# A change to a kernel

A Trainium2 kernel in Tile for eight cores. Each change is traced through the code before it is run; then its result is given, and at the end why.

## The reference

~~~python
import numpy as np
import jax
import jax.numpy as jnp
def _softmax(x, axis=-1):
    return jax.nn.softmax(x, axis=axis)
def _gelu(x):
    return jax.nn.gelu(x, approximate=True)
def _silu(x):
    return jax.nn.silu(x)
def _sigmoid(x):
    return jax.nn.sigmoid(x)
def _layernorm(x, axis=-1, eps=1e-05):
    m = jnp.mean(x, axis=axis, keepdims=True)
    v = jnp.var(x, axis=axis, keepdims=True)
    return (x - m) / jnp.sqrt(v + eps)
def _scatter_add(tgt, idx, src, axis=0):
    return tgt.at[idx].add(src)
def _segment_sum(src, seg, n):
    return jax.ops.segment_sum(src, seg, n)
kernel_name = 'mk_adj_resnorm_d2_adj_r2_215f1f'
def setup_float32(seed: int=0):
    np.random.seed(seed)
    _w = jnp.asarray
    def _rec_inputs():
        import jax
        import jax.numpy as jnp
        _gk = jax.random.key(0)
        x = -0.000929 + 1 * jax.random.normal(jax.random.fold_in(_gk, 1), (4096, 128), jnp.float32)
        _w = (1.0 + jnp.arange(4096, dtype=jnp.float32)) ** (-0.5)
        _w = _w / _w.mean()
        _pij = jnp.clip(0.000488281 * _w[:, None] * _w[None, :], 0.0, 1.0)
        _a = jax.random.uniform(jax.random.fold_in(_gk, 2), (4096, 4096)) < _pij
        _a = jnp.logical_or(_a, jnp.eye(4096, dtype=bool))
        _af = _a.astype(jnp.float32)
        adj = _af
        return (x, adj)
    x, adj = _rec_inputs()
    def _L0_gnn_setup():
        import jax, jax.numpy as jnp
        import numpy as np
        N = 4096
        D = 128
        EDGE_P = 0.005
        key = jax.random.key(0)
        kx, ka, kb = jax.random.split(key, 3)
        x = jax.random.normal(kx, (N, D), dtype=jnp.float32)
        adj = (jax.random.uniform(ka, (N, N)) < EDGE_P).astype(jnp.float32)
        adj = jnp.maximum(adj, jnp.eye(N, dtype=jnp.float32))
        beta = jax.random.uniform(kb, (1,), dtype=jnp.float32)
        return {'x': x, 'adj': adj, 'beta': beta}
    _L0_gnn_all = _L0_gnn_setup()
    _L0_gnn_in = {k: v for k, v in _L0_gnn_all.items() if k in ('beta',)}
    del _L0_gnn_all
    def _L1_gnn_setup():
        import jax, jax.numpy as jnp
        import numpy as np
        N = 5000
        IN_C = 128
        OUT_C = 128
        key = jax.random.key(0)
        k1, k2, k3 = jax.random.split(key, 3)
        x = jax.random.normal(k1, (N, IN_C), dtype=jnp.float32)
        edge_index = jax.random.uniform(k2, (N, N), dtype=jnp.float32)
        limit = float(np.sqrt(6.0 / (IN_C + OUT_C)))
        weight = jax.random.uniform(k3, (IN_C, OUT_C), dtype=jnp.float32, minval=-limit, maxval=limit)
        return {'x': x, 'edge_index': edge_index, 'weight': weight}
    _L1_gnn_all = _L1_gnn_setup()
    _L1_gnn_in = {k: v for k, v in _L1_gnn_all.items() if k in ('weight',)}
    del _L1_gnn_all
    return {'x': x, 'adj': adj, 'L0_gnn_beta': _L0_gnn_in['beta'], 'L1_gnn_weight': _L1_gnn_in['weight']}
def reference_float32(x, adj, L0_gnn_beta, L1_gnn_weight):
    import jax
    import jax.numpy as jnp
    def _L0_gnn_ref(x, adj, beta):
        import jax, jax.numpy as jnp
        import numpy as np
        N = 4096
        D = 128
        EDGE_P = 0.005
        norm2 = jnp.linalg.norm(x, axis=1, keepdims=True)
        cos = beta[0] * (x @ x.T) / (norm2 @ norm2.T + 1e-07)
        masked = cos + (1.0 - adj) * -1000000000.0
        P = jax.nn.softmax(masked, axis=1)
        return P @ x
    def _L1_gnn_ref(x, edge_index, weight):
        import jax, jax.numpy as jnp
        import numpy as np
        N = 5000
        IN_C = 128
        OUT_C = 128
        support = jnp.matmul(x, weight)
        output = jnp.matmul(edge_index, support)
        return output
    x = _layernorm(x + _L0_gnn_ref(x, adj, L0_gnn_beta), axis=-1)
    x = _layernorm(x + _L1_gnn_ref(x, adj, L1_gnn_weight), axis=-1)
    return x
_drawn_inputs = setup_float32
def setup_float32(seed=0):
    import zlib
    import numpy as np
    out = dict(_drawn_inputs(seed))
    spreads = {}
    factors = {}
    for name, (base, spread) in spreads.items():
        noise = np.random.default_rng([zlib.crc32(name.encode()), seed]).standard_normal(out[name].shape)
        drawn = base * np.exp(spread * noise) if base else spread * noise
        out[name] = jnp.asarray(drawn.astype(out[name].dtype))
    for name, factor in factors.items():
        out[name] = (out[name] * factor).astype(out[name].dtype)
    return out
def setup_inputs():
    return {k: jnp.asarray(v).astype(jnp.bfloat16) for k, v in setup_float32(0).items()}
def reference(**inputs):
    out = reference_float32(**{k: v.astype(jnp.float32) for k, v in inputs.items()})
    return jax.tree.map(lambda v: v.astype(jnp.bfloat16), out)
~~~

## The kernel

This version passes the check below.

~~~python
from contextlib import ExitStack
from concourse import bass, mybir
from concourse.libnrt import PhysicalAddress, get_dma_mask_from_physical, logical_to_physical_core_id
from concourse.masks import make_identity
N, D, NC, P = 4096, 128, 8, 128
R = N // NC
NB = R // P
NT = N // P
BETA_FAR = 0x4181
F32 = mybir.dt.float32
BF = mybir.dt.bfloat16
ALU = mybir.AluOpType
ACT = mybir.ActivationFunctionType
ENG = mybir.EngineType
AX = mybir.AxisListType.X
def physical(arm, logical):
    core = logical_to_physical_core_id(logical, arm.node_id_4, trn_type="TRN2")
    return PhysicalAddress.from_phys(core, node_id=arm.node_id_4)
def engines_to(src, dst):
    return get_dma_mask_from_physical(src.phys, dst.phys)
def input_shard_spec():
    mesh = ("core_a", "core_b", "hbm")
    return {"x": (mesh, None), "adj": (mesh, None)}
def true_max_attention(tc, work, ps_s, ps_t, ident, x_aug, x_own, adjT, beta_t, keep):
    nc = tc.nc
    xs = work.tile([P, NT, D], BF, name="sl_xs", tag="sl_xs", bufs=1)
    xrT = work.tile([P, N], BF, name="sl_xrT", tag="sl_xrT", bufs=1)
    njb = work.tile([P, N], F32, name="sl_njb", tag="sl_njb", bufs=1)
    lg = work.tile([P, N], F32, name="sl_lg", tag="sl_lg", bufs=1)
    eb = work.tile([P, N], BF, name="sl_eb", tag="sl_eb", bufs=1)
    ownT = work.tile([P, P], BF, name="sl_ownT", tag="sl_ownT", bufs=1)
    ones = work.tile([P, P], F32, name="sl_ones", tag="sl_ones", bufs=1)
    betaf = work.tile([P, 1], F32, name="sl_beta", tag="sl_beta", bufs=1)
    length = work.tile([P, 1], F32, name="sl_len", tag="sl_len", bufs=1)
    ss = work.tile([P, 1], F32, name="sl_ss", tag="sl_ss", bufs=1)
    sq = work.tile([P, D], F32, name="sl_sq", tag="sl_sq", bufs=1)
    dg = work.tile([P, P], F32, name="sl_dg", tag="sl_dg", bufs=1)
    dn = work.tile([P, R], F32, name="sl_dn", tag="sl_dn", bufs=1)
    mk = work.tile([P, R], F32, name="sl_mk", tag="sl_mk", bufs=1)
    et = work.tile([P, P], BF, name="sl_et", tag="sl_et", bufs=1)
    acc = work.tile([P, D], F32, name="sl_acc", tag="sl_acc", bufs=1)
    pt = ps_t.tile([P, NB, P], BF, name="sl_pt", tag="pt")
    pf = ps_t.tile([P, P], F32, name="sl_pf", tag="pt")
    ps = ps_s.tile([P, R], F32, name="sl_s", tag="s")
    nc.vector.tensor_copy(betaf[:], beta_t[:])
    nc.vector.memset(ones[:], 1.0)
    nc.vector.tensor_copy(xs[:].rearrange("p (c b) d -> p b c d", b=NB), x_aug[:, :, :, 0:D])
    def rows(tile, k, n=D):
        return tile[:, bass.ds(k, 1), 0:n].rearrange("p a d -> p (a d)")
    def measure(src):
        nc.vector.tensor_mul(sq[:], src, src)
        nc.vector.reduce_sum(ss[:], sq[:], axis=AX)
        nc.vector.tensor_scalar_add(ss[:], ss[:], 1e-30)
        nc.scalar.activation(ss[:], ss[:], ACT.Ln)
        nc.scalar.activation(length[:], ss[:], ACT.Exp, scale=0.5)
    def turned(dst, src):
        nc.tensor.transpose(pt[:, 0, :], src, ident[:])
        nc.vector.tensor_copy(dst, pt[:, 0, :])
    with tc.For_i(0, NT) as t:
        measure(rows(xs, t))
        turned(xrT[:, bass.ds(t * P, P)], rows(xs, t))
        nc.vector.tensor_scalar_mul(dg[:], ident[:], length[:])
        nc.tensor.matmul(pf[:], lhsT=ones[:], rhs=dg[:], start=True, stop=True)
        nc.vector.tensor_copy(njb[:, bass.ds(t * P, P)], pf[:])
    with tc.For_i(0, NB) as b:
        measure(rows(x_own, b))
        turned(ownT[:], rows(x_own, b))
        with tc.For_i(0, NC) as c:
            q = bass.ds(c * R, R)
            nc.tensor.matmul(ps[:], lhsT=ownT[:], rhs=xrT[:, q], start=True, stop=True)
            nc.vector.tensor_scalar(
                out=dn[:], in0=njb[:, q], scalar1=length[:], scalar2=1e-7, op0=ALU.mult, op1=ALU.add
            )
            nc.vector.reciprocal(dn[:], dn[:])
            nc.vector.scalar_tensor_tensor(
                out=lg[:, q], in0=ps[:], scalar=betaf[:], in1=dn[:], op0=ALU.mult, op1=ALU.mult
            )
            for k in range(NB):
                src = adjT[:, bass.ds(c * NB + k, 1), bass.ds(b * P, P)].rearrange("p a d -> p (a d)")
                nc.tensor.transpose(pt[:, k, :], src, ident[:])
            nc.vector.tensor_scalar(
                out=mk[:], in0=pt[:].rearrange("p a b -> p (a b)"), scalar1=1.0, scalar2=1e9,
                op0=ALU.subtract, op1=ALU.mult,
            )
            nc.vector.tensor_add(lg[:, q], lg[:, q], mk[:])
        nc.vector.reduce_max(ss[:], lg[:], axis=AX)
        nc.vector.tensor_scalar_mul(ss[:], ss[:], -1.0)
        nc.scalar.activation(eb[:], lg[:], ACT.Exp, bias=ss[:], scale=1.0, accum_out=length[:])
        nc.vector.reciprocal(length[:], length[:])
        nc.vector.memset(acc[:], 0.0)
        with tc.For_i(0, NT) as t:
            turned(et[:], eb[:, bass.ds(t * P, P)])
            nc.tensor.matmul(pf[:], lhsT=et[:], rhs=rows(xs, t), start=True, stop=True)
            nc.vector.tensor_add(acc[:], acc[:], pf[:])
        nc.vector.scalar_tensor_tensor(
            out=rows(x_own, b), in0=acc[:], scalar=length[:], in1=rows(x_own, b), op0=ALU.mult, op1=ALU.add
        )
    nc.vector.memset(keep[:], 0.0)
    nc.vector.memset(x_aug[:, :, :, D : D + 1], 2.0**100)
def kernel(tc, ins, outs):
    nc = tc.nc
    x, adj, beta, w = ins["x"], ins["adj"], ins["L0_gnn_beta"], ins["L1_gnn_weight"]
    out = outs[0]
    groups = [list(range(NC))]
    with ExitStack() as st:
        const = st.enter_context(tc.sbuf_pool(name="const", bufs=1))
        big = st.enter_context(tc.sbuf_pool(name="big", bufs=1))
        work = st.enter_context(tc.sbuf_pool(name="work", bufs=2))
        small = st.enter_context(tc.sbuf_pool(name="small", bufs=4))
        dram = st.enter_context(tc.tile_pool(name="dram", bufs=1, space=bass.MemoryType.DRAM))
        ps_s = st.enter_context(tc.psum_pool(name="ps_s", bufs=2))
        ps_u = st.enter_context(tc.psum_pool(name="ps_u", bufs=1))
        ps_t = st.enter_context(tc.psum_pool(name="ps_t", bufs=2))
        st.enter_context(
            tc.manual_schedule(engines={ENG.PE, ENG.Activation, ENG.DVE, ENG.Pool, ENG.SP})
        )
        nc.scalar.preload_act_table_set("natural_log_exp_and_others")
        x_aug = big.tile([P, NB, NC, 130], BF, name="x_aug")
        adjT = big.tile([P, NT, R], BF, name="adjT")
        x_own = big.tile([P, NB, 130], BF, name="x_own")
        beta_t = const.tile([P, 1], BF, name="beta_t")
        w_t = const.tile([P, D], BF, name="w_t")
        nc.sync.dma_start(out=x_own[:, :, 0:D], in_=x[:, :].rearrange("(b p) d -> p b d", p=P))
        nc.sync.dma_start(out=beta_t[:], in_=beta[None, :].to_broadcast([P, 1]))
        nc.sync.dma_start(out=w_t[:], in_=w[:, :])
        junk = const.tile([P, 512], BF, name="junk")
        nc.vector.memset(junk[:], 0.0)
        eps7 = const.tile([P, 1], F32, name="eps7")
        nc.gpsimd.memset(eps7[:], 1e-7)
        eps5 = const.tile([P, 1], F32, name="eps5")
        nc.gpsimd.memset(eps5[:], 1e-5)
        keep = const.tile([P, 1], F32, name="keep")
        nc.gpsimd.memset(keep[:], 1.0)
        nc.gpsimd.memset(x_own[:, :, D:130], 1.0)
        ident = const.tile([P, P], BF, name="ident")
        make_identity(nc, ident[:])
        ss = const.tile([P, NB], F32, name="ss")
        ro = const.tile([P, NB], F32, name="ro")
        r_all = const.tile([P, NC, NB], F32, name="r_all")
        sqo = work.tile([P, NB, D], BF, name="sqo", tag="sqo", bufs=1)
        sqa = work.tile([P, NB, D], BF, name="sqa", tag="sqa", bufs=1)
        xno = big.tile([P, NB, D], BF, name="xno")
        xn = [big.tile([P, NB, D], BF, name=f"xn{c}") for c in range(NC)]
        def rsqrt(out_ap, in_ap, eps, nm, n):
            ln = small.tile([P, n], F32, name=f"ln{nm}", tag=f"ln{n}")
            nc.scalar.activation(ln[:], in_ap, ACT.Ln, bias=eps[:], scale=1.0)
            nc.scalar.activation(out_ap, ln[:], ACT.Exp, scale=-0.5)
        with tc.collective(replica_groups=groups, shared_outs=[x_aug[:], r_all[:]], sems=NB + 1) as c0:
            def spread_x(b):
                return c0.remote_dma_broadcast_einops(
                    x_aug[:, b], x_own[:, b], remote_sem=c0.sems[b], repeat="R p f -> S p R f"
                )
            got = [spread_x(0), spread_x(1)]
            bits = nc.values_load(beta.bitcast(mybir.dt.uint16)[None, :])
            warm = ps_s.tile([P, 2, R], F32, name="warm", tag="s")
            for k in range(7):
                nc.tensor.matmul(warm[:, 0, :], lhsT=junk[:, 0:P], rhs=junk[:], start=True, stop=True)
            nc.vector.tensor_mul(sqo[:, 0:2, :], x_own[:, 0:2, 0:D], x_own[:, 0:2, 0:D])
            nc.vector.tensor_reduce(ss[:, 0:2], sqo[:, 0:2, :], axis=AX, op=ALU.add)
            for b in range(2, NB):
                nc.scalar.activation(sqa[:, b, :], x_own[:, b, 0:D], ACT.Square, accum_out=ss[:, b : b + 1])
            rsqrt(ro[:], ss[:], eps7, "own", NB)
            inc0 = c0.remote_dma_broadcast_einops(r_all[:], ro[:], remote_sem=c0.sems[NB], repeat="R p f -> S p R f")
            got += [spread_x(2), spread_x(3)]
            for b in (0, 1):
                nc.vector.tensor_scalar_mul(xno[:, b, :], x_own[:, b, 0:D], ro[:, b : b + 1])
            for b in (2, 3):
                nc.scalar.activation(xno[:, b, :], x_own[:, b, 0:D], ACT.Copy, scale=ro[:, b : b + 1])
            c0.wait_inc(c0.sems[NB], inc0, acquire=[r_all[:]])
            for b in range(NB):
                c0.wait_inc(c0.sems[b], got[b], acquire=[x_aug[:, b]])
        for h in range(2):
            for q in range(2):
                nc.sync.dma_start_transpose(
                    out=adjT[:, 16 * q : 16 * q + 16, 256 * h : 256 * h + 256],
                    in_=adj[256 * h : 256 * h + 256, 2048 * q : 2048 * q + 2048],
                )
        with tc.If((bits & 0x7FFF) >= BETA_FAR, preferred_fallthrough_block=True):
            true_max_attention(tc, work, ps_s, ps_t, ident, x_aug, x_own, adjT, beta_t, keep)
        betaf = const.tile([P, 1], F32, name="betaf")
        negbias = const.tile([P, 1], F32, name="negbias")
        xT = [big.tile([P, NB, P], BF, name=f"xT{c}") for c in range(NC)]
        xiT = const.tile([P, R], BF, name="xiT")
        pto = ps_t.tile([P, NB, P], BF, name="pto", tag="pt")
        def quad(g):
            return (slice(2 * g, 2 * g + 2), slice(0, 2)) if g < 2 else (slice(0, NB), slice(g, g + 1))
        def tiles(g):
            bs, cs = quad(g)
            return [(b, c) for b in range(bs.start, bs.stop) for c in range(cs.start, cs.stop)]
        def by_quad(ap, g):
            return ap.rearrange("p (b c) d -> p b c d", c=2 if g < 2 else 1)
        def scale(g, eng):
            bs, cs = quad(g)
            nb, ncc = bs.stop - bs.start, cs.stop - cs.start
            eng.tensor_tensor(
                out=by_quad(xn[g][:], g), in0=x_aug[:, bs, cs, 0:D],
                in1=r_all[:, cs, bs].rearrange("p c b -> p b c").unsqueeze(3).to_broadcast([P, nb, ncc, D]),
                op=ALU.mult,
            )
        pt = {}
        def turn_x(c):
            pt[c] = ps_t.tile([P, NB, P], BF, name=f"pt{c}", tag="pt")
            for b in range(NB):
                nc.tensor.transpose(pt[c][:, b, :], xn[c][:, b, :], ident[:])
        def take_x(c):
            nc.vector.tensor_copy(xT[c][:], pt[c][:])
        nc.vector.tensor_mul(betaf[:], beta_t[:], keep[:])
        nc.vector.scalar_tensor_tensor(
            out=negbias[:], in0=betaf[:], scalar=-1.0, in1=betaf[:], op0=ALU.mult, op1=ALU.min
        )
        for b in range(NB):
            nc.tensor.transpose(pto[:, b, :], xno[:, b, :], ident[:])
        nc.scalar.activation(xiT[:], pto[:].rearrange("p a b -> p (a b)"), ACT.Copy, scale=betaf[:])
        scale(0, nc.vector)
        turn_x(0)
        take_x(0)
        warm2 = ps_s.tile([P, 2, R], F32, name="warm2", tag="s")
        for k in range(2):
            nc.tensor.matmul(warm2[:, 0, :], lhsT=junk[:, 0:P], rhs=junk[:], start=True, stop=True)
        E, s_t = {}, {}
        def scores(n):
            h, c = n // NC, n % NC
            s_t[n] = ps_s.tile([P, NB, 2 * P], F32, name=f"s{n}", tag="s")
            for b in range(NB):
                nc.tensor.matmul(
                    s_t[n][:, b, :], lhsT=xT[c][:, b, :], rhs=xiT[:, h * 256 : h * 256 + 256], start=True, stop=True
                )
        def expo(n):
            E[n] = work.tile([P, NB, 2 * P], BF, name=f"e{n}", tag="e", bufs=10)
            nc.scalar.activation(E[n][:], s_t[n][:], ACT.Exp, bias=negbias[:], scale=1.0)
        def mask(n, eng=nc.vector):
            h, g = n // NC, n % NC
            bs, cs = quad(g)
            of = adjT[:].rearrange("p (c b) i -> p b c i", b=NB)[:, bs, cs, h * 256 : h * 256 + 256]
            v = by_quad(E[n][:], g)
            eng.tensor_mul(v, v, of)
        u = {}
        def sums(b):
            return u[b // 2][:, b, :] if b < 2 else u[b - 1][:]
        def values(n, k):
            h, g = n // NC, n % NC
            for t, (b, c) in enumerate(tiles(g)):
                nc.tensor.matmul(
                    sums(2 * h + k), lhsT=E[n][:, t, k * P : (k + 1) * P], rhs=x_aug[:, b, c, 0 : D + 1],
                    start=(g == 0 and t == 0 and (h == 1 or k == 0)), stop=(g == NC - 1 and t == NB - 1),
                    skip_group_check=True,
                )
        y_bf = [big.tile([P, D], BF, name=f"y_bf{b}") for b in range(NB)]
        y_all = [big.tile([P, NC, D], BF, name=f"y_all{b}") for b in range(NB)]
        z_bf = [big.tile([P, D], BF, name=f"z_bf{i}") for i in range(NB)]
        z_all = [dram.tile([NC, P, D], BF, name=f"z_all{i}", addr_space="Local") for i in range(NB)]
        def moments(h_ap, nm):
            stats = small.tile([P, 6], F32, name=f"st{nm}", tag="st")
            nc.vector.bn_stats(out=stats[:], in_=h_ap)
            mv = small.tile([P, 2], F32, name=f"mv{nm}", tag="mv")
            nc.vector.bn_aggr(out=mv[:], in_=stats[:])
            return mv
        def inv_std(mv, nm):
            rs = small.tile([P, 1], F32, name=f"rs{nm}", tag="rs")
            rsqrt(rs[:], mv[:, 1:2], eps5, nm, 1)
            return rs
        hm, mv, rd, rs, st6, lnv = {}, {}, {}, {}, {}, {}
        def divide(b):
            rd[b] = small.tile([P, 1], F32, name=f"rd{b}", tag="rd")
            nc.vector.reciprocal(rd[b][:], sums(b)[:, D : D + 1])
        def residual(b):
            hm[b] = work.tile([P, D], F32, name=f"h{b}", tag="h")
            nc.vector.scalar_tensor_tensor(
                out=hm[b][:], in0=sums(b)[:, 0:D], scalar=rd[b][:], in1=x_own[:, b, 0:D], op0=ALU.mult, op1=ALU.add,
            )
        def stats(b):
            st6[b] = small.tile([P, 6], F32, name=f"sta{b}", tag="st")
            nc.vector.bn_stats(out=st6[b][:], in_=hm[b][:])
        def aggregate(b):
            mv[b] = small.tile([P, 2], F32, name=f"mva{b}", tag="mva")
            nc.vector.bn_aggr(out=mv[b][:], in_=st6[b][:])
        def spread(b):
            rs[b] = inv_std(mv[b], f"a{b}")
        def finish(b):
            nc.vector.tensor_scalar(
                out=y_bf[b][:], in0=hm[b][:], scalar1=mv[b][:, 0:1], scalar2=rs[b][:],
                op0=ALU.subtract, op1=ALU.mult,
            )
        def attend(a, b):
            divide(a)
            divide(b)
            residual(a)
            residual(b)
            stats(a)
            stats(b)
            aggregate(a)
            spread(a)
            aggregate(b)
            spread(b)
            finish(a)
            finish(b)
        u[0] = ps_u.tile([P, 2, D + 1], F32, name="u0", tag="u0")
        scale(1, nc.vector)
        for g in (2, 3, 5, 6, 7):
            scale(g, nc.gpsimd)
        turn_x(1)
        take_x(1)
        LAG = 6
        masked = iter(range(16))
        for n in range(16):
            scores(n)
            expo(n)
            if 0 < n < NC - 1:
                turn_x(n + 1)
                take_x(n + 1)
            if n == 1:
                scale(4, nc.vector)
            if n >= LAG:
                if n == LAG + NC:
                    u[1] = ps_u.tile([P, D + 1], F32, name="u1", tag="u1")
                    u[2] = ps_t.tile([P, D + 1], F32, name="u2", tag="pt")
                mask(n - LAG)
                values(n - LAG, 0)
                values(n - LAG, 1)
        attend(0, 1)
        for n in (10, 11, 12, 13):
            mask(n)
            values(n, 0)
            values(n, 1)
        mask(14)
        values(14, 0)
        mask(15)
        values(15, 0)
        values(14, 1)
        values(15, 1)
        attend(2, 3)
        with tc.collective(
            replica_groups=groups, shared_outs=[t[:] for t in y_all + z_all], sems=2 * NB
        ) as cc:
            inc = [
                cc.remote_dma_broadcast_einops(
                    y_all[b][:], y_bf[b][:], remote_sem=cc.sems[b], repeat="R p f -> S p R f"
                )
                for b in range(NB)
            ]
            agg = {}
            for i in range(2):
                t = ps_s.tile([P, 2, R], F32, name=f"agg{i}", tag="s")
                agg[i], agg[i + 2] = t[:, 0, 0:P], t[:, 1, 0:P]
            def l1(b, i):
                for r in range(NC):
                    nc.tensor.matmul(
                        agg[i], lhsT=y_all[b][:, r, :], rhs=adjT[:, r * NB + b, i * P : (i + 1) * P],
                        start=(b == 0 and r == 0), stop=(b == NB - 1 and r == NC - 1),
                    )
            aggs = [big.tile([P, P], BF, name=f"aggs{i}") for i in range(NB)]
            o = {}
            def keep_agg(i):
                nc.scalar.copy(aggs[i][:], agg[i])
            def project(i):
                if i < 2:
                    o[i] = ps_t.tile([P, D], F32, name=f"o{i}", tag="pt")
                else:
                    o[i] = ps_u.tile([P, D], F32, name=f"o{i}", tag=f"u{i - 2}")
                nc.tensor.matmul(o[i][:], lhsT=ident[:], rhs=y_bf[i][:], start=True, stop=False)
                nc.tensor.matmul(o[i][:], lhsT=aggs[i][:], rhs=w_t[:], start=False, stop=True)
            def normalise(i):
                mo = moments(o[i][:], f"b{i}")
                ri = inv_std(mo, f"b{i}")
                nc.vector.tensor_scalar(
                    out=z_bf[i][:], in0=o[i][:], scalar1=mo[:, 0:1], scalar2=ri[:],
                    op0=ALU.subtract, op1=ALU.mult,
                )
            def wait_y(b):
                cc.wait_inc(cc.sems[b], inc[b], acquire=[y_all[b][:]])
            for b in range(2):
                wait_y(b)
                for i in range(NB):
                    l1(b, i)
            wait_y(2)
            l1(2, 0)
            l1(2, 1)
            wait_y(3)
            l1(3, 0)
            keep_agg(0)
            l1(3, 1)
            keep_agg(1)
            project(0)
            normalise(0)
            l1(2, 2)
            l1(3, 2)
            keep_agg(2)
            project(1)
            normalise(1)
            l1(2, 3)
            project(2)
            normalise(2)
            l1(3, 3)
            keep_agg(3)
            project(3)
            normalise(3)
            rows = out[:, :].rearrange("(r b p) d -> b r p d", b=NB, p=P)
            for arm in tc.SwitchCoreId([ENG.Pool, ENG.SP, ENG.Activation], n=512):
                rank = arm.logical % NC
                chip = [physical(arm, arm.logical - rank + r) for r in range(NC)]
                for i in range(NB):
                    if rank:
                        cc.remote_dma(
                            z_all[i][rank, :, :], z_bf[i][:], remote_sem=cc.sems[NB + i], pid=chip[0].pnc,
                            routing_id=chip[0].rid, dma_engine_mask=engines_to(chip[rank], chip[0]),
                        )
                    else:
                        nc.scalar.dma_start(out=rows[i, 0, :, :], in_=z_bf[i][:])
                if rank == 0:
                    for i in range(NB):
                        total = sum(engines_to(c, chip[0]).bit_count() for c in chip[1:])
                        cc.wait_inc(cc.sems[NB + i], total, acquire=[z_all[i][:, :, :]])
                        nc.sync.dma_start(
                            out=rows[i, 1:NC, :, :].rearrange("r (s q) d -> s r (q d)", s=16),
                            in_=z_all[i][1:NC, :, :].rearrange("r (s q) d -> s r (q d)", s=16),
                        )
~~~

## The check

Each version is built for the chip and then run in the instruction-level simulator with its race detector on. The run must end, and the outputs must be finite and agree with the reference within bounds. A version can fail by a data race, a semaphore race, a deadlock, NaN or inf, wrong values, a read of memory that it has not written, or a refusal by the build. The simulator fills memory that was never written with NaN and refuses most reads of bytes that still belong to an earlier tile. Tile gives a tile its slot at its first write; tiles of one tag take their slots in the order in which the code first writes them, while other ready work may be reordered; a deadlock over slots is found when the kernel is built. The race detector takes semaphore waits and drains, with what follows from them, as order. Queue order serves between TensorE's matmuls and transposes, except in the row-tile case below; on another engine it does not order a compute instruction's write after an earlier compute instruction's read, whatever the distance. It also counts as data races, when nothing orders them, two engines on one PSUM bank and 32-partition quadrant, reads included; two matmuls from different row tiles of one tiling mode into one bank and quadrant; and two Pool instructions in which different Q7 cores both read or both write the same 16 partitions, the cores being counted from each operand's start partition. A wait on an engine's compute instruction covers its earlier compute instructions. Most reads of SBUF or PSUM bytes last written under another tensor's name are refused, padding included.

## Change 1, to the kernel above

~~~diff
--- before.py
+++ after.py
@@ -300,26 +300,42 @@
             scale(g, nc.gpsimd)
         turn_x(1)
         take_x(1)
+        turn_x(2)
         LAG = 6
-        masked = iter(range(16))
         for n in range(16):
             scores(n)
             expo(n)
-            if 0 < n < NC - 1:
-                turn_x(n + 1)
-                take_x(n + 1)
-            if n == 1:
+            if n + 3 < NC:
+                turn_x(n + 3)
+            if n + 2 < NC:
+                take_x(n + 2)
+            if n == 0:
                 scale(4, nc.vector)
             if n >= LAG:
                 if n == LAG + NC:
                     u[1] = ps_u.tile([P, D + 1], F32, name="u1", tag="u1")
                     u[2] = ps_t.tile([P, D + 1], F32, name="u2", tag="pt")
+                    mask(10, nc.gpsimd)
                 mask(n - LAG)
                 values(n - LAG, 0)
                 values(n - LAG, 1)
-        attend(0, 1)
+            if n == LAG + NC:
+                for b in (0, 1):
+                    divide(b)
+                for b in (0, 1):
+                    residual(b)
+                for b in (0, 1):
+                    stats(b)
+                for b in (0, 1):
+                    aggregate(b)
+        spread(0)
+        spread(1)
         for n in (10, 11, 12, 13):
-            mask(n)
+            if n != 10:
+                mask(n)
+            if n == 11:
+                finish(0)
+                finish(1)
             values(n, 0)
             values(n, 1)
         mask(14)
~~~

### Trace

1. What each hunk alters, in order.
 - `turn_x(2)` is added before the loop. It uses tag `pt` of `ps_t` (bufs=2, one bank a slot) and reads `xn[2]`.
 - `masked` is dropped. It was an unused iterator.
 - In the loop, `turn_x(n + 1)`/`take_x(n + 1)` for n=1..6 become `turn_x(n + 3)` for n=0..4 and `take_x(n + 2)` for n=0..5.
 - `scale(4, nc.vector)` moves from n=1 to n=0.
 - At n=14, `mask(10, nc.gpsimd)` is added, so Pool writes `E[10]` in SBUF.
 - Also at n=14, after `values(8, 1)`, come divide, residual, stats and aggregate for b=0,1. They read `u[0]` in PSUM and use tags `rd`, `h`, `st`, `mva`.
 - `spread(0)` and `spread(1)` follow the loop. `finish(0)` and `finish(1)` follow `mask(11)`. `mask(10)` on Vector and `attend(0, 1)` are gone.

2. Coverage of transposes and copies. Before the loop: turns 0, 1, 2 and takes 0, 1. Loop turns are n=0→3, 1→4, 2→5, 3→6, 4→7. Loop takes are n=0→2, 1→3, and so on to 5→7. Each of the eight chunks is turned and taken once. `scores(n)` reads `xT[n % 8]`: `scores(1)` uses the take before the loop, `scores(2)` the take of trip 0, and `scores(7)` the take of trip 5. Trips 8 to 15 reuse finished tiles. No `xT` is read before it is written.

3. Is each `xn[c]` written before its turn? `turn_x(2)` reads `xn[2]`, whose writer `for g in (2, 3, 5, 6, 7): scale(g, nc.gpsimd)` stands above it. `xn[3]` for trip 0 is in the same list. `xn[4]` is read by `turn_x(4)` in trip 1, and `if n == 0: scale(4, nc.vector)` puts its writer one trip earlier. Had that stayed at n=1, it would have stood after the turn; the move prevents this. Chunks 5, 6, 7 are Pool's.

4. `pt` slots. First writes run pto(A), pt0(B), pt1(A), pt2(B), pt3(A), pt4(B), pt5(A), pt6(B), pt7(A), u2(B), then o0 and o1. pt2 needs pt0 free, done by `take_x(0)`. pt3 in trip 0 precedes `take_x(2)` in code, but needs only pt1's slot, freed by `take_x(1)` before the loop. pt4 in trip 1 needs pt2, freed by `take_x(2)` in trip 0. pt7 in trip 4 needs pt5, taken in trip 3. u2 in trip 14 needs pt6, taken in trip 4. At most two are ever live, so the lookahead fits bufs=2 exactly.

5. Can the in-order queues close a cycle? All engines are under `manual_schedule`, so each queue is taken in code order.
 - Early part: TensorE does turn 1, turn 2 (waits on Pool scale 2), scores 0, turn 3 (waits on take 1 and Pool scale 3), scores 1, turn 4 (waits on take 2 and scale 4). Vector does scale 1, take 1, take 2, scale 4, take 3. Take 2 waits on turn 2, which does not depend on scale 4. Take 3 waits on turn 3, which stands before turn 4. Pool's scales need only `x_aug` and `r_all`.
 - Scores: `s2` needs `expo(0)`, which follows `scores(0)`.
 - Every wait points to something earlier, so this part drains.

6. The `E` ring, bufs=10. E[10] takes E[0]'s slot at n=10, and `values(0, 1)` was issued at n=6. E[14] takes E[4]'s slot, whose last values are at n=10. E[15] takes E[5]'s, last read at n=11. The move of `mask(10)` to Pool adds no tile.

7. Is the Pool mask legal and ordered? `mask(10, nc.gpsimd)` has h=1, g=2, so `quad(2)` is b 0..3 and c=2. The operand `v` is [P,4,1,256] of `E[10]`, and `of` has the same shape on `adjT` columns 256..511. All are SBUF bf16, so the Trainium skill's ban on GpSimd in PSUM is not touched. Output and `in0` coincide element for element. `expo(10)` wrote `E[10]` at n=10, before the mask in code, and `values(10, 0)` after the loop reads the result; these are tracked accesses to one tile, so semaphores are placed across engines. `if n != 10: mask(n)` keeps Vector from masking it a second time (masking twice would be harmless with 0/1 values, but would add work). Masks 0..9 run in the loop, 11..15 after it: none is missing.

8. Do two Pool instructions meet across cores? Pool's scales and this mask all start at partition 0 with 128 partitions, so core k handles 16k..16k+15 in each. They also write different tiles. The mask reads `adjT`, filled by the DMA transposes, a dependency of a tracked tile.

9. Is `u[0]` complete at n=14? `values(7, 0)` and `values(7, 1)`, carrying `stop`, are issued at n=13. Trip 14 issues `values(8, ...)` into `u[1]` and `u[2]`, by `u[b - 1]`, in other banks. `divide` and `residual` therefore read finished sums. Trip 15 writes s15, u1 and u2, and Vector's reads are confined to u0's bank. Reciprocal and residual each take one PSUM tensor input.

10. Does the split attention keep its chain? `divide`, `residual`, `stats`, `aggregate` fill `rd`, `hm`, `st6`, `mv` for 0 and 1. `spread` after the loop reads `mv` and writes `rs`. `finish` at n=11 reads `hm`, `mv`, `rs` and writes `y_bf`. Each Python name is set before use. ScalarE meets spread after `expo(15)`, needing only aggregate from trip 14. Vector's finish waits on ScalarE, and ScalarE waits on nothing later in Vector.

11. Rings of the small tiles. Tag `h` is in `work` with bufs=2: h0 and h1 now live from trip 14 to `finish`. h2 is first written by `residual(2)` in `attend(2, 3)`, after both finishes, so there is no slot cycle. Tags `rd`, `st`, `mva`, `rs`, `ln1` have bufs=4, and only two tiles of each are live before `attend(2, 3)`. The fifth `st`, from `moments`, comes after `bn_aggr` of the first.

12. TensorE after the loop: values 10 waits on Pool's mask, values 11 on Vector's `mask(11)`, which stands before the finishes. The accumulation flags for u1 and u2 are untouched: `start` falls at n=8, `stop` at n=15, and 8..15 are issued for each k. `o2` later takes u0's slot, freed by `residual(1)`. Pool's later remote work lies after the mask with no wait back into it.

13. Weighing. No stale read, slot cycle, missing mask or bank clash was found. The riskiest new access is Pool's in-place write of `E[10]`, closed by the tracked dependencies from `expo(10)` and to `values(10, 0)`, with `if n != 10` removing the second mask. The next is the two-deep `pt` lookahead, closed by `take_x(n + 2)` in each trip before `turn_x(n + 4)` in the next. The forecast is that it passes.

Verdict before the run: it passes the check (chance of passing: 89 in 100).

### Result

The version passed the check.

## Why change 1 passed

A near version produced NaN or inf:

~~~text
concourse.bass_interp.WorkerFailure: Worker process crashed during simulation: 2 (exit code 1), 3 (exit code 1), 4 (exit code 1), 5 (exit code 1), 6 (exit code 1), 7 (exit code 1), 8 (exit code 1)
Worker 2 raised bass_rust.NonfiniteError: pt4_402 has 65536 nan elements, 100%
(The other workers' errors are in this exception's `raised`, and on stderr.)
~~~

From that version to this one:

~~~diff
--- before.py
+++ after.py
@@ -310,5 +310,5 @@
             if n + 2 < NC:
                 take_x(n + 2)
-            if n == 1:
+            if n == 0:
                 scale(4, nc.vector)
             if n >= LAG:
~~~

The easiest place to break is the order of `xn[4]`'s writer and its transpose. With the lookahead at `turn_x(n + 3)`, chunk 4 is turned in trip 1, and within a trip `turn_x` stands before `scale(4, nc.vector)`. `if n == 0:` puts the writer in trip 0, so `xn[4]` is filled before TensorE reads it. The rule comes from the code: a read traced before any write has no producer to wait for.

The near version differs only in `if n == 1:`. There `turn_x(4)` is traced before the scale of the same trip, reads a tile never written, and copies the simulator's NaN fill into PSUM. The message names `pt4_402` with 65536 NaN elements, 100%. That is 128 partitions x 4 blocks x 128 columns, the whole of `pt4`, as four transposes of an unwritten `xn[4]` would give.

In the kernel before change 1, `turn_x(n + 1)` reached chunk 4 at trip 3, so a scale in trip 1 was early enough.

The other new accesses hold: `pt` alternates over two slots with each copy before the slot's next first write, and `mask(10, nc.gpsimd)` lies between `expo(10)` and `values(10, 0)`.

On a chip. No chip run of this version is shown, and a pass in the simulator leaves that open.

The trace in hindsight. The forecast was right. Step 3 decided it: it matched `turn_x(4)` in trip 1 with its writer in trip 0 and noted that at n=1 the scale "would have stood after the turn", which the near version's NaN in `pt4_402` confirms. The recount agrees: five turns in the loop (chunks 3 to 7), six copies (2 to 7), `E[10]` in `E[0]`'s slot, and `u[0]` complete after `values(7, 1)` in trip 13. Step 13 ranks Pool's mask and the `pt` slots as the riskiest, while the near run failed on the scale order; step 3 had already closed that. The pass settles, for the checker, the slot cycles, Pool's mask and the bank use of steps 4 to 9.

To carry over. When a loop's lookahead is lengthened, recompute for each consumed index the trip and the position within it where its producer is issued; a producer placed by a literal trip number must still be traced before the consumer.
